# A change to a kernel

A Trainium2 kernel in Tile. Each change is traced through the code before it is run; then its result is given, and at the end why.

## The inputs

The reference program's inputs, by name, type and shape:

~~~text
x: float32 [16, 128, 1024]
ctx_4096: float32 [16, 128, 1024]
mask_SxS2_bk0: bool [128, 128]
L0_xattn_w_q: float32 [1024, 1024]
L0_xattn_w_k: float32 [256, 1024]
L0_xattn_w_v: float32 [256, 1024]
L0_xattn_w_out: float32 [1024, 1024]
L0_ffn_w12: float32 [2048, 1024]
L0_ffn_b12: float32 [2048]
L0_ffn_w3: float32 [1024, 1024]
L0_ffn_b3: float32 [1024]
~~~

## The kernel

This version passes the check below. Parts that the changes do not touch are left out, as marked.

~~~python
import itertools
from collections import deque
from contextlib import ExitStack
import concourse.bass as bass
import concourse.tile as tile
from concourse import mybir
from concourse.bass import ds, ts
from concourse.masks import make_identity
from concourse._compat import with_exitstack
F32 = mybir.dt.float32
U8 = mybir.dt.uint8
AF = mybir.ActivationFunctionType
ALU = mybir.AluOpType
AX = mybir.AxisListType
ENGINES = mybir.EngineType
PSUM = bass.MemoryType.PSUM
P = 128
D = 1024
KC = D // P
HC = KC // 2
B = 16
S = 128
G = 8
GH = 2
GL = 4
HPG = 4
DH = 32
KV = G * DH
NT = B // 2
# ... lines 30 to 42 left out
RIGHT = [
# ... lines 44 to 60 left out
NBLOCK, NPROD, LEAD = 8, 26, 10
class Stream:
    def __init__(self):
        self.work, self.debt = deque(), 0.0
    def add(self, *gens):
        self.work.extend(gens)
    def run(self, cost):
        self.debt += cost
        while self.work and self.debt > 0:
            gen = self.work[0]
            try:
                self.debt -= next(gen)
            except StopIteration:
                self.work.remove(gen)
        if not self.work:
            self.debt = 0.0
# ... lines 77 to 82 stand in the diff
        self.give(credit)
    def give(self, n):
        self.credit += n
        while self.work and self.work[0][0] <= self.credit:
            cost, fn = self.work.popleft()
            self.credit -= cost
            fn()
    def finish(self):
        self.give(100)
@with_exitstack
def xattn_ffn_kernel(
    ctx: ExitStack,
    tc: tile.TileContext,
    x: bass.AP,
    xT: bass.AP,
    ctxT: bass.AP,
    mask: bass.AP,
    wkv: bass.AP,
    wq: bass.AP,
    wq_rows: bass.AP,
    wo: bass.AP,
# ... lines 104 to 108 left out
):
    nc = tc.nc
    ctx.enter_context(tc.manual_schedule(engines={ENGINES.PE}))
# ... lines 112 to 116 left out
    def unit(shape, name):
        return units.tile([P, *shape], F32, tag="unit", name=name)
    def temp(shape, name):
        return temps.tile([P, *shape], F32, tag="tmp", name=name)
    def bank(name):
        return psum.tile([P, 512], F32, tag="ps", name=name)
# ... lines 123 to 126 left out
    keep = const.tile([P, S], U8, tag="keep", name="keep")
    drop = const.tile([P, S], F32, tag="drop", name="drop")
    b12_sb = const.tile([P, 2 * KC], F32, tag="b12", name="b12_sb")
    nc.scalar.preload_act_table_set("natural_log_exp_and_others")
    def load(src, shape, name, eng=nc.sync):
        t = unit(shape, name)
        eng.dma_start(t, src)
        return t
    def chain(ps, pairs, cost=0.87, start=True, stop=True):
        for i, (lhsT, rhs) in enumerate(pairs):
            nc.tensor.matmul(
                ps, lhsT, rhs, start=start and i == 0, stop=stop and i == len(pairs) - 1,
                skip_group_check=True,
            )
            yield cost
    def mean_var(xt, dst, name):
        st = small.tile([P, 2, nc.vector.BN_STATS_DIM], F32, tag="st", name=f"st_{name}")
        for h in range(2):
            nc.vector.bn_stats(st[:, h, :], xt[:, ts(h, 512)])
        mv = small.tile([P, 2], F32, tag="mv", name=f"mv_{name}")
        nc.vector.bn_aggr(mv, st)
        nc.vector.tensor_copy(dst, mv)
    def inv_std(mr, name):
        n = mr.shape[2]
        v, t = (small.tile([P, NT], F32, tag=f"inv_std{i}", name=f"is{i}_{name}", bufs=2)[:, :n] for i in range(2))
        y = mr[:, 1, :]
        nc.gpsimd.tensor_scalar(v, y, EPS, None, ALU.add)
        nc.scalar.activation(t, v, AF.Ln)
        nc.scalar.activation(y, t, AF.Exp, scale=-0.5)
        nc.gpsimd.tensor_mul(t, y, y)
        nc.gpsimd.tensor_mul(t, t, v)
        nc.gpsimd.tensor_scalar(t, t, -0.5, 1.5, ALU.mult, ALU.add)
        nc.gpsimd.tensor_mul(y, y, t)
    def seven_right(block, name, late):
        R, raw = {}, {}
        def blk(h, c):
            def fn():
                raw[h, c] = [block(2 * h + e, c) for e in range(2)]
                if (h, c) != (0, 1):
                    R[{(0, 0): 1, (1, 0): 2, (1, 1): 3}[h, c]] = raw[h, c]
            return 2, fn
        def diff(i, a, b, eng, out=None):
            def fn():
                t = out() if out else [unit([2, 512], f"{name}_T{i}_{e}") for e in range(2)]
                for e in range(2):
                    eng.tensor_sub(t[e], a()[e], b()[e])
                R[i] = t
            return (0 if out else 2), fn
        return R, [
            blk(0, 0), blk(0, 1),
            diff(5, lambda: raw[0, 1], lambda: raw[0, 0], nc.vector), blk(1, 1),
            diff(6, lambda: raw[1, 1], lambda: R[5], nc.vector), blk(1, 0),
            diff(7, lambda: raw[1, 1], lambda: raw[0, 1], late, out=lambda: raw[0, 1]),
            diff(4, lambda: raw[1, 0], lambda: R[6], late),
        ]
    def left_sums(*operands):
        made = []
        for ((A11, A12), (A21, A22)), name in operands:
            Sm = [unit([2, HC, P], f"{name}_S{i}") for i in range(2)]
            n = HC // len(A11)
            S1, S2, S3, S4 = ([Sm[i // 2][:, i % 2, ts(e, n)] for e in range(HC // n)] for i in range(4))
            made.append({1: A11, 2: A12, 3: S4, 4: A22, 5: S1, 6: S2, 7: S3, "A21": A21})
        for op, out, a, b in (("+", 5, "A21", 4), ("-", 6, 5, 1), ("-", 7, 1, "A21"), ("-", 3, 2, 6)):
            for A in made:
                for e in range(len(A[out])):
                    put(nc.gpsimd, A[out][e], A[a][e], op, A[b][e])
        return made
    def product(A, R, i):
        chunks = [piece[:, c, :] for piece in A[i] for c in range(piece.shape[1])]
        return [(chunk, R[i][c // 2][:, c % 2, :]) for c, chunk in enumerate(chunks)]
    def seven(A, R, name, done, hook=lambda j: None, order=(1, 5, 6, 2, 7, 3, 4)):
        banks = {}
        parted = order[1] == 2
        for j, i in enumerate(order):
            k = {2: 2 if parted else 1, 3: 5, 4: 7}.get(i, i)
            if i == k:
                banks[k] = bank(f"{name}_b{k}")
            yield from chain(banks[k], product(A, R, i), start=i == k, stop=parted and i == 1 or i not in (1, 5, 7))
            if i == 1:
                p1 = temp([512], f"{name}_p1")
                nc.scalar.copy(p1, banks[1])
            if i == 6:
                u1 = temp([512], f"{name}_u1")
                nc.vector.tensor_add(u1, banks[6], p1)
                u3 = temp([512], f"{name}_u3")
                nc.vector.tensor_add(u3, banks[5], u1)
            if i == 2:
                done((0, 0), p1 if parted else None, banks[k])
            if i == 7:
                done((1, 1), u3, banks[7])
            if i == 3:
                done((0, 1), u1, banks[5])
            if i == 4:
                done((1, 0), u1, banks[7])
            hook(j + 1)
    def put(eng, out, a, op, b):
        (eng.tensor_add if op == "+" else eng.tensor_sub)(out, a, b)
    class Right:
        def __init__(self, block, name):
            self.v, self.block, self.name = {}, block, name
            self.order = []
            for r in (r for _, r, _, _ in PRODUCTS):
                self.need(r)
        def need(self, r):
            if r in self.order:
                return
            if r >= NBLOCK:
                a, _, b = RIGHT[r - NBLOCK]
                self.need(a)
                self.need(b)
            self.order.append(r)
        def advance(self, count):
            for r in self.order[len(self.v) : max(count, 0)]:
# ... lines 240 to 243 left out
                self.v[r] = unit([2, 512], f"{self.name}_R{r}")
                put(nc.vector, self.v[r], self.v[a], op, self.v[b])
    class Left:
        def __init__(self, blocks, name):
            self.v, self.name = list(blocks), name
        def advance(self, due):
            while (i := len(self.v) - 16) < len(LEFT) and LEFT_DUE[i] <= due:
                if i % 4 == 0:
                    self.group = unit([4, 2, P], f"{self.name}_L{i // 4}")
                a, op, b = LEFT[i]
                t = self.group[:, i % 4]
                put(nc.vector, t, self.v[a], op, self.v[b])
                self.v.append(t)
    def bilinear(A, R, name, hook, direct):
        sign = {n: -1 if n in NEGATIVE else 1 for _, _, _, n in PRODUCTS if n is not None}
        left = {n: len(TERMS.get(n, ())) + (n in sign) for n in {*sign, *TERMS}}
        banks, have = {}, {}
        def term(n, t, s, psum=False, own=False):
# ... lines 262 to 268 left out
            (a, sa, keep), b, sb = have.pop(n), t, s
            out = a if keep else temp([512], f"{name}_n{n}")
            if sa == sb:
                nc.vector.tensor_add(out, b, a)
            elif sa > 0:
# ... lines 274 to 277 left out
            if left[n] == 0:
                value(n, *have.pop(n)[:2])
# ... lines 280 to 284 left out
        def evict(n, ps):
            if n in TERMS and (n in have or n < NBLOCK):
                term(n, ps, sign[n], psum=True)
                return
            t = temp([512], f"{name}_c{n}")
            nc.scalar.copy(t, ps)
            if n in TERMS:
                term(n, t, sign[n], own=True)
            else:
                value(n, t, sign[n])
        for i, (l, r, k, n) in enumerate(PRODUCTS):
            start = k not in banks
            if start:
                banks[k] = bank(f"{name}_b{k}")
            stop = not any(k == p[2] for p in PRODUCTS[i + 1 :])
            yield from chain(banks[k], [(A.v[l][:, c, :], R.v[r][:, c, :]) for c in range(2)], start=start, stop=stop)
            if n is not None and (n in TERMS or any(n == m for t in TERMS.values() for m, _ in t)):
                evict(n, banks[k])
# ... lines 303 to 309 stand in the diff
    def tick():
        for item in list(later):
            item[0] -= 1
            if item[0] <= 0:
                later.remove(item)
                stream.work.appendleft(item[1])
    def load_xs(t):
        xs[t] = load(x[t], [D], f"xs_{t}")
    def stats(t):
        mean_var(xs.pop(t), mr[t // NT][:, :, t % NT], f"a{t}")
    def turn_V(T, c, r, t):
        pt = bank(f"vt_{T}_{c}_{r}").rearrange("p (t k) -> p t k", t=4)
        for i in range(4):
            nc.tensor.transpose(pt[:, i, :], t[:, ts(i, S)], ident)
            yield 0.17
        if (T, c) not in V:
            V[T, c] = unit([4, KV], f"V_{T}_{c}")
        nc.scalar.copy(V[T, c][:, :, ts(r, P)], pt)
    def key_home(T, c, r):
# ... lines 329 to 338 stand in the diff
    def centre(i):
        ws, rows = raw_q[i], rows_in.pop(i)
        total = small.tile([P, 4], F32, tag="wm_sum", name=f"wm_sum_{i}", bufs=2)
        spread = temp([HC, P], f"wm_{i}")
        for r in range(4):
            nc.scalar.activation(rows[r], rows[r], AF.Identity, accum_out=total[:, r : r + 1])
            nc.scalar.activation(spread[:, r], ident, AF.Identity, scale=total[:, r : r + 1])
        yield 0.0
        ps = bank(f"wm_{i}").rearrange("p (r f) -> p r f", r=HC)
        nc.tensor.matmul(ps, mean_of, spread, start=True, stop=True)
# ... lines 349 to 408 stand in the diff
        T, (c, i) = t // NT, divmod(t % NT, 4)
        toks, rstd = ts(i, S), mr[T][:, 1, t % NT : t % NT + 1]
        ps = [bank(f"s_{t}_{gh}_{gl}").rearrange("p (h k) -> p h k", h=HPG) for gl in range(GL)]
        for j in range(HPG):
# ... lines 413 to 419 stand in the diff
        for two in range(2):
            nmax = small.tile([P, 2, HPG], F32, tag="nmax", name=f"nmax_{t}_{gh}_{two}")
            for e in range(2):
                s = ps[2 * two + e]
                nc.vector.scalar_tensor_tensor(
                    s, s, rstd, drop.unsqueeze(1).to_broadcast([P, HPG, S]), ALU.mult, ALU.add,
                )
                nc.vector.tensor_reduce(nmax[:, e], s, AX.X, ALU.max, negate=True)
            total = small.tile([P, 2, HPG], F32, tag="sum", name=f"sum_{t}_{gh}_{two}")
            for e in range(2):
                gl = 2 * two + e
                p = temp([HPG, S], f"p_{t}_{gh}_{gl}")
                for j in range(HPG):
                    nc.scalar.activation(
                        p[:, j, :], ps[gl][:, j, :], AF.Exp, bias=nmax[:, e, j : j + 1],
                        accum_out=total[:, e, j : j + 1],
                    )
                numbers.append(p)
            inv = small.tile([P, 2, HPG], F32, tag="inv", name=f"inv_{t}_{gh}_{two}")
            nc.vector.reciprocal(inv, total)
            for e in range(2):
                p = numbers[2 * two + e]
                nc.gpsimd.tensor_mul(p, p, inv[:, e].unsqueeze(2).to_broadcast([P, HPG, S]))
        return numbers
    def flip(bt, gh, gl, p):
        pt = bank(f"pt_{bt}_{gh}_{gl}").rearrange("p (h k) -> p h k", h=HPG)
        for j in range(HPG):
            nc.tensor.transpose(pt[:, j, :], p[:, j, :], ident)
        pT = temp([HPG, S], f"pT_{bt}_{gh}_{gl}")
        nc.vector.tensor_copy(pT, pt)
        return pT
    def values(t, gh, pTs):
        T, (c, i) = t // NT, divmod(t % NT, 4)
        if gh == 0:
            OT[t] = unit([KC, S], f"OT_{t}")
        o = bank(f"o_{t}_{gh}").rearrange("p (h k) -> p h k", h=HPG)
        for gl in range(GL):
            nc.tensor.matmul(
                o[ds(gl * DH, DH), :, :], V[T, c][:, i, ts(gh * GL + gl, DH)], pTs[gl],
                start=True, stop=True,
            )
        nc.scalar.copy(OT[t][:, ts(gh, HPG), :], o)
        if gh == GH - 1 and t < B - 2:
            spilled[t] = tc.dram_tile([P, KC, S], F32, name=f"OT_dram_{t}")
            nc.sync.dma_start(spilled[t], OT.pop(t))
    x1_dram, xn_dram, xnT = {}, {}, {}
    def load_pair(r):
        for t in (2 * r, 2 * r + 1):
            if t in spilled:
# ... lines 469 to 474 stand in the diff
    def into(xp):
        def done(rc, s, ps):
            part = xp[rc[0]][:, ts(rc[1], 512)]
            if s is not None:
                nc.gpsimd.tensor_add(part, part, s)
# ... lines 480 to 491 stand in the diff
                next(after["norm"])
            if r == B // 2 - 1:
                follow(-1, j)
        yield from seven(left_in.pop(r), wo_R, f"O{r}", into(xp), hook)
        after[r] = xp
    after, last = {}, {}
    def settle(*rs, on=None):
        n = 2 * len(rs)
        xs = [xp for r in rs for xp in after.pop(r)]
        mf = small.tile([P, 3, 4], F32, tag="mrf", name=f"mr_f{rs[0]}", bufs=4)[:, :, :n]
        for i in range(n):
            mean_var(xs[i], mf[:, :2, i], f"f{rs[0]}_{i}")
            yield
        inv_std(mf, f"f{rs[0]}")
        if on is nc.scalar:
            nc.vector.scalar_tensor_tensor(mf[:, 2, :], mf[:, 0, :], -1.0, mf[:, 1, :], ALU.mult, ALU.mult)
        for i in range(n):
            t = 2 * rs[0] + i
            xn = unit([D], f"xn_{t}")
            mean, rstd, shift = (mf[:, e, i : i + 1] for e in range(3))
            if on is nc.scalar:
# ... lines 513 to 515 left out
            xn_dram[t] = tc.dram_tile([P, D], F32, name=f"xn_dram_{t}")
            nc.sync.dma_start(xn_dram[t], xn)
            if t >= NT:
                nc.vector.tensor_add(xs[i], xs[i], last["b3"])
            x1_dram[t] = tc.dram_tile([P, D], F32, name=f"x1_dram_{t}")
            nc.sync.dma_start(x1_dram[t], xs[i])
            yield
    xn_in = {}
    def load_xn(t):
        xn_in[t] = load(xn_dram[t], [D], f"xnr_{t}")
    def turn(t):
        col, j = divmod(t, 4)
        if j == 0:
            for q in range(4):
                xnT[q, col] = unit([2, 512], f"xnT_{q}_{col}")
        xn = xn_in.pop(t)
        for h in range(2):
            pt = bank(f"xt_{t}_{h}").rearrange("p (c k) -> p c k", c=HC)
            for c in range(HC):
                nc.tensor.transpose(pt[:, c, :], xn[:, ts(h * HC + c, P)], ident)
                yield 0.17
            for i in range(2):
# ... lines 538 to 549 stand in the diff
        load_c(nc.sync, 0, 0, slice(0, 1))
        load_w(nc.scalar, 0, 0)
        load_c(nc.scalar, 0, 0, slice(1, 2))
        load_w(nc.sync, 1, 0)
        load_c(nc.sync, 1, 0)
        load_w(nc.sync, 2, 0)
        load_c(nc.scalar, 2, 0)
        load_w(nc.sync, 3, 0)
        load_c(nc.scalar, 3, 0)
        for q in range(4):
            load_w(nc.sync, q, 1)
        for q, c in ((0, 1), (1, 1), (2, 1), (3, 1)):
            load_c(nc.sync if q % 2 else nc.scalar, q, c)
        nc.sync.dma_start(b12_sb, b12)
        nc.sync.dma_start(keep, mask)
    warm = bank("warm")
    for _ in range(6):
        nc.tensor.matmul(warm[:, :P], mean_of, mean_of, start=True, stop=True)
    raw_q[0] = [load(wq[0, q], [4, 2, P], f"wq_0_{q}") for q in range(4)]
    load_rows(0)
    def loader(src, name):
        return lambda q, c: load(src[q, c], [2, 512], f"{name}_{q}_{c}")
    ctx_R, ctx_work = zip(*(
# ... lines 573 to 618 stand in the diff
            for g in list(live):
                for _ in range(n):
                    try:
                        yield next(g)
                    except StopIteration:
# ... lines 624 to 647 stand in the diff
            stream.run(share * 0.15)
            pTs = []
            for gl in range(GL):
                if pending is not None:
                    pTs.append(flip(*pending[:2], gl, pending[2][gl]))
                stream.run(share * 0.15)
            if pending is not None:
                ready = (*pending[:2], pTs)
            pending = (t, gh, p)
        if T == 0:
            stream.finish()
    stream.run(3.0)
    values(*ready)
    stream.run(5.0)
    pTs = []
    for gl in range(GL):
        pTs.append(flip(*pending[:2], gl, pending[2][gl]))
        stream.run(2.5)
    stream.finish()
    values(*pending[:2], pTs)
    plan = {}
    def at(n, j, fn, *args):
        plan.setdefault((max(n, -1), j if n >= -1 else 1), []).append((fn, args))
    def follow(n, j):
# ... lines 672 to 679 stand in the diff
    X, XI = {}, {}
    def outer_right(i, h, c):
        B11, B12, B21, B22 = (xnT.get((2 * K + h, 2 * C + c)) for K in range(2) for C in range(2))
        x = X.setdefault(i, {})
        if i == 5:
            x[h, c] = B11
            nc.vector.tensor_sub(B11, B12, B11)
        elif i == 6:
            x[h, c] = unit([2, 512], f"X6_{h}_{c}")
            nc.vector.tensor_sub(x[h, c], B22, X[5][h, c])
        elif i == 7:
            x[h, c] = B12
            nc.vector.tensor_sub(B12, B22, B12)
        elif i == 4:
            x[h, c] = B21
            nc.vector.tensor_sub(B21, B21, X[6][h, c])
        else:
            x[h, c] = {1: B11, 2: B21, 3: B22}[i]
    def inner_right(i, k):
        x, r = X[i], XI.setdefault(i, {})
# ... lines 700 to 702 left out
        a, b = {5: (x[0, 1], x[0, 0]), 6: (x[1, 1], r.get(5)), 7: (x[1, 1], x[0, 1]), 4: (x[1, 0], r.get(6))}[k]
        r[k] = x[0, 1] if k == 7 and i in (7, 4) else unit([2, 512], f"X{i}_T{k}")
        nc.vector.tensor_sub(r[k], a, b)
    quarter, outer, inner, S_dram = {}, {}, {}, {}
    def load_quarter(g, R, K):
        quarter[g, R, K] = load(w12[g, R, K], [2, 2, 2, P], f"w_{g}_{R}{K}")
    def outer_sum(g, i):
        w = {(R, K): quarter.get((g, R, K)) for R in range(2) for K in range(2)}
        out, x, op, y = {
            5: (w[1, 1], w[1, 0], "+", w[1, 1]), 6: (w[0, 0], outer.get((g, 5)), "-", w[0, 0]),
            3: (outer.get((g, 6)), w[0, 1], "-", outer.get((g, 6))), 7: (w[1, 0], w[0, 0], "-", w[1, 0]),
        }[i]
        put(nc.vector if i == 5 else nc.gpsimd, out, x, op, y)
        outer[g, i] = out
    def keep_sum(g, i):
        S_dram[g, i] = tc.dram_tile([P, 2, 2, 2, P], F32, name=f"S{i}_dram_{g}")
        nc.sync.dma_start(S_dram[g, i], outer[g, i])
    def load_sum(g, i):
        outer[g, i] = load(S_dram[g, i], [2, 2, 2, P], f"S{i}r_{g}")
    def inner_left(g, i, k):
# ... lines 723 to 725 left out
        A11, A12, A21, A22 = (s[:, h, r] for r in range(2) for h in range(2))
        if k == 1:
            inner[g, i] = {1: [A11], 2: [A12], 4: [A22], "unit": unit([4, 2, P], f"L{i}_{g}")}
            return
        A = inner[g, i]
        op, a, b, e = {
            5: ("+", A21, A22, 0), 6: ("-", None, A11, 1), 7: ("-", A11, A21, 2), 3: ("-", A12, None, 3),
        }[k]
        out = A["unit"][:, e]
        a, b = (A[5][0], b) if k == 6 else (a, A[6][0]) if k == 3 else (a, b)
        put(nc.gpsimd, out, a, op, b)
        A[k] = [out]
    results, sums_dram = {}, {}
    def hold(g, i):
        results[g, i] = [unit([2, 512], f"M{i}_{g}_{r}") for r in range(2)]
    def store(g, i, s):
        sums_dram[g, s] = [tc.dram_tile([P, 2, 512], F32, name=f"{s}{r}_dram_{g}") for r in range(2)]
        for r in range(2):
            nc.sync.dma_start(sums_dram[g, s][r], results[g, i][r])
    def fetch(g, s):
        results[g, s.lower()] = [load(sums_dram[g, s][r], [2, 512], f"{s}r_{g}_{r}") for r in range(2)]
    def gather(g, to, frm):
        for r in range(2):
            out, x = ((sums_dram if k in ("U", "V") else results)[g, k][r] for k in (to, frm))
            nc.gpsimd.dma_start(out, x, accum_op=ALU.add)
    def gates(g, k, R, C):
        x = results[g, k]
        m = 2 * g + R
        nc.scalar.activation(x[0], x[0], AF.Silu, bias=b12_sb[:, m : m + 1])
    def gated(g, k, R, C):
        x = results[g, k]
        m = 2 * g + R
        nc.vector.scalar_tensor_tensor(x[1], x[1], b12_sb[:, KC + m : KC + m + 1], x[0], ALU.add, ALU.mult)
        for c in range(2):
            nc.sync.dma_start(hT_dram[2 * C + c][m], x[1][:, c])
    def step(n):
        g, i = STEPS[n]
        def done(rc, s, ps):
            dst, u, v = (results[g, k][rc[0]][:, rc[1]] if (g, k) in results else None for k in (i, "u", "v"))
            if dst is None:
                nc.vector.tensor_add(u, u, ps)
                if s is not None:
                    nc.vector.tensor_add(u, u, s)
                return
            if s is None:
                nc.scalar.copy(dst, ps)
            else:
                nc.vector.tensor_add(dst, s, ps)
            if i == 5:
                nc.vector.tensor_add(v, v, ps if s is None else dst)
        yield from seven(
            inner.pop((g, i)), {k: [t] for k, t in XI[i].items()}, f"F{n}", done, lambda j: follow(n, j), INNER
        )
    def finish(n, *args, late=1):
        at(n, late, gates, *args)
        at(n, late + 2, gated, *args)
    for n, (g, i) in enumerate(STEPS):
        if i in (1, 2, 4):
            at(n - 2, 2, load_quarter, g, i // 2 // 2, (i + 1) // 3)
        elif i != 3:
            at(n - 2, 2, load_sum, g, i)
        for e, k in enumerate((1, 5, 6, 7, 3)):
            at(n - 1, 3 + e, inner_left, g, i, k)
        if i == 1:
            for e, (R, K) in enumerate(((1, 0), (1, 1), (0, 0))):
                at(n + 1, 4 + e, load_quarter, g, R, K)
# ... lines 792 to 821 left out
    def made(i, blocks, sums):
        for (n, j), hc in zip(blocks, ((0, 0), (0, 1), (1, 1), (1, 0))):
# ... lines 824 to 836 left out
    made(4, [quiet(n, 1)[0] for n in range(11, 15)], sums(*(quiet(n, 1)[0] for n in range(19, 23))))
    A, x1_in = {}, {}
# ... lines 839 to 847 left out
        A[k] = Left([raw[q][:, :, ts(i, P)] for i in range(4) for q in range(4)], f"A{k}")
# ... lines 849 to 855 left out
    def summed(k):
# ... lines 857 to 862 left out
        def hook(i):
            if k >= 2 and i < 4:
                add_b3(k, i)
            follow(N + (26 * k + i) // 7, (26 * k + i) % 7 + 1)
            if k == 0:
                w3_R.advance(i + 22)
            A[k].advance(i + LEAD)
            if k < 3:
                if i == 22:
                    load_x1(k + 1)
                if i == 15:
                    load_left(k + 1)
                if i > 15:
                    A[k + 1].advance(i + LEAD - NPROD)
# ... lines 877 to 890 left out
    for t, when in zip(range(8, B), ((-1, 5), (-1, 6), (0, 3), (0, 6), (1, 3), (1, 6), (2, 3), (2, 6))):
# ... lines 892 to 896 left out
        for _ in range(2 if i < 8 else 0):
# ... lines 898 to 913 left out
    with tc.manual_schedule(engines={ENGINES.PE, ENGINES.DVE, ENGINES.Activation, ENGINES.Pool, ENGINES.SP}):
# ... lines 915 to 927 left out
def kernel(**inputs):
# ... lines 929 to 932 left out
    wq, wo = a["L0_xattn_w_q"], a["L0_xattn_w_out"]
    wq = wq.reshape(GH, GL, HPG, DH, D).transpose(0, 2, 1, 3, 4).reshape(D, D)
    wo = wo.reshape(D, GH, GL, HPG, DH).transpose(0, 1, 3, 2, 4).reshape(D, D)
    wkv = np.concatenate([a["L0_xattn_w_k"], a["L0_xattn_w_v"]], axis=0)
    w12 = a["L0_ffn_w12"].reshape(2, 4, 2, P, 2, 2, 2, P).transpose(1, 2, 4, 7, 5, 0, 6, 3)
    xT, ctxT = (
# ... lines 939 to 955 left out
    arrays, args = {}, []
    for name, v in ins.items():
        v = np.ascontiguousarray(v)
        arrays[f"in_{name}_dram"] = v
        args.append(
            nc.dram_tensor(f"in_{name}_dram", v.shape, mybir.dt.from_np(v.dtype), kind="ExternalInput").ap()
        )
    args.append(nc.dram_tensor("out_0_dram", (B, S, D), F32, kind="ExternalOutput").ap())
# ... lines 964 to 967 left out
~~~

## The check

Each version is built for the chip and then run in the instruction-level simulator with its race detector on. The run must end, and the outputs must be finite and agree with the reference within bounds. A version can fail by a data race, a semaphore race, a deadlock, NaN or inf, wrong values, a read of memory that it has not written, or a refusal by the build. The simulator fills memory that was never written with NaN and refuses most reads of bytes that still belong to an earlier tile. Tile gives a tile its slot at its first write; tiles of one tag take their slots in the order in which the code first writes them, while other ready work may be reordered; a deadlock over slots is found when the kernel is built.

## Change 1, to the kernel above

~~~diff
--- before.py
+++ after.py
@@ -77,6 +77,11 @@
     def finish(self):
         while self.work:
             self.run(1e9)
+class Pieces:
+    def __init__(self, made):
+        self.made = made
+    def __getitem__(self, k):
+        return [self.made[k]]
 class Feed:
     def __init__(self, work, credit):
         self.work, self.credit = deque(work), 0
@@ -303,7 +308,6 @@
             hook(i)
     KT, V, QT = {}, {}, {}
     mr = [const.tile([P, 2, NT], F32, tag=f"mr{T}", name=f"mr_{T}") for T in range(2)]
-    wq_dram = [tc.dram_tile([P, 2, KC, P], F32, name=f"wq_dram_{m}") for m in range(4)]
     later, xs = [], {}
     def soon(n, gen):
         later.append([n, gen])
@@ -329,10 +333,6 @@
         if (T, c) not in KT:
             KT[T, c] = unit([GH, 512], f"K_{T}_{c}")
         return KT[T, c][:, r, :]
-    def query_home(T, c, m):
-        if (T, c, m // 2) not in QT:
-            QT[T, c, m // 2] = unit([2, 512], f"Q_{T}_{c}_{m // 2}")
-        return QT[T, c, m // 2][:, m % 2, :]
     rows_in = {}
     def load_rows(i):
         rows_in[i] = [load(wq_rows[4 * i + r], [D], f"wqr_{i}_{r}") for r in range(4)]
@@ -349,60 +349,209 @@
         for q in range(4):
             for c in range(2):
                 nc.vector.scalar_tensor_tensor(ws[q][:, :, c], ws[q][:, :, c], QSCALE, ps, ALU.mult, ALU.subtract)
+        yield 0.87
+    qplan = {}
+    def q_at(n, j, fn, *args):
+        qplan.setdefault((n, j), []).append((fn, args))
+    def q_follow(n, j):
+        for fn, args in qplan.pop((n, j), ()):
+            fn(*args)
+    OUTER = (1, 2, 3, 6, 5, 7, 4)
+    INNER = (1, 5, 6, 7, 2, 3, 4)
+    Q_STEPS = [(g, i) for i in OUTER for g in range(2)]
+    xq, Y, YI = {}, {}, {}
+    def load_xq(K, C, h, c):
+        xq[2 * K + h, 2 * C + c] = load(xT[C][2 * K + h, c], [2, 512], f"xq_{2 * K + h}_{2 * C + c}")
+    def q_outer_right(i, h, c):
+        B11, B12, B21, B22 = (xq.get((2 * K + h, 2 * C + c)) for K in range(2) for C in range(2))
+        y = Y.setdefault(i, {})
+        if i in (1, 2, 3):
+            y[h, c] = {1: B11, 2: B21, 3: B22}[i]
+            return
+        out, x, z = {
+            5: (B11, B12, B11), 6: (None, B22, Y.get(5, {}).get((h, c))), 7: (B12, B22, B12),
+            4: (B21, B21, Y.get(6, {}).get((h, c))),
+        }[i]
+        y[h, c] = out if out is not None else unit([2, 512], f"Y6_{h}_{c}")
+        nc.vector.tensor_sub(y[h, c], x, z)
+    def q_inner_right(i, k):
+        y, r = Y[i], YI.setdefault(i, {})
+        for e, hc in ((1, (0, 0)), (2, (1, 0)), (3, (1, 1))):
+            r.setdefault(e, y[hc])
+        a, b = {5: (y[0, 1], y[0, 0]), 6: (y[1, 1], r.get(5)), 7: (y[1, 1], y[0, 1]), 4: (y[1, 0], r.get(6))}[k]
+        r[k] = y[0, 1] if k == 7 and i in (7, 4) else unit([2, 512], f"Y{i}_T{k}")
+        nc.vector.tensor_sub(r[k], a, b)
+    q_left, q_inner, q_dram = {}, {}, {}
+    def q_part(g, R, K):
+        return [raw_q[g][2 * K + h][:, ts(R, 2)] for h in range(2)]
+    def q_outer_left(g):
+        A11, A12, A21, A22 = (q_part(g, R, K) for R in range(2) for K in range(2))
+        S = {k: unit([2, 2, 2, P], f"QS{k}_{g}") for k in (5, 6, 7, 3)}
+        for k, a, op, b in (
+            (5, A21, "+", A22), (6, S[5], "-", A11), (3, A12, "-", S[6]), (7, A11, "-", A21),
+        ):
             for h in range(2):
-                nc.sync.dma_start(wq_dram[2 * i + h][:, :, ts(q, 2), :], ws[q][:, ts(h, 2)])
-        yield 0.87
+                x, z = (t[:, h] if t in (S[5], S[6]) else t[h] for t in (a, b))
+                put(nc.gpsimd, S[k][:, h], x, op, z)
+        for k in (2, 3, 6, 5, 7, 4):
+            t = q_dram[g, k] = tc.dram_tile([P, 2, 2, 2, P], F32, name=f"QS{k}_dram_{g}")
+            if k in S:
+                nc.sync.dma_start(t, S[k])
+            else:
+                for h in range(2):
+                    nc.sync.dma_start(t[:, h], {2: A12, 4: A22}[k][h])
+    def q_load_left(g, i):
+        t = load(q_dram[g, i], [2, 2, 2, P], f"QL_{g}_{i}")
+        q_left[g, i] = [t[:, h] for h in range(2)]
+    def q_inner_left(g, i, k):
+        if i == 1:
+            q_left[g, i] = q_part(g, 0, 0)
+        A11, A12, A21, A22 = (q_left[g, i][h][:, r] for r in range(2) for h in range(2))
+        if k == 1:
+            q_inner[g, i] = {1: [A11], 2: [A12], 4: [A22], "unit": unit([4, 2, P], f"QI{i}_{g}")}
+            return
+        A = q_inner[g, i]
+        op, a, b, e = {
+            5: ("+", A21, A22, 0), 6: ("-", None, A11, 1), 7: ("-", A11, A21, 2), 3: ("-", A12, None, 3),
+        }[k]
+        a, b = (A[5][0], b) if k == 6 else (a, A[6][0]) if k == 3 else (a, b)
+        A[k] = [A["unit"][:, e]]
+        put(nc.gpsimd, A[k][0], a, op, b)
+    q_sum, q_sum_dram, q_out = {}, {}, {}
+    def q_hold(g, i):
+        q_sum[g, i] = [unit([2, 512], f"QM{i}_{g}_{r}") for r in range(2)]
+    def q_store(g, i, to):
+        q_sum_dram[g, to] = [tc.dram_tile([P, 2, 512], F32, name=f"Q{to}{r}_dram_{g}") for r in range(2)]
+        for r in range(2):
+            nc.sync.dma_start(q_sum_dram[g, to][r], q_sum[g, i][r])
+    def q_fetch(g, frm):
+        q_sum[g, frm.lower()] = [load(q_sum_dram[g, frm][r], [2, 512], f"Q{frm}r_{g}_{r}") for r in range(2)]
+    def q_gather(g, to, frm):
+        for r in range(2):
+            o, x = ((q_sum_dram if k in ("U", "V") else q_sum)[g, k][r] for k in (to, frm))
+            nc.gpsimd.dma_start(o, x, accum_op=ALU.add)
+    def q_final(g, k, R, T):
+        for r in range(2):
+            m = 4 * g + 2 * R + r
+            t = q_out[T, m] = tc.dram_tile([P, 2, 512], F32, name=f"Q_dram_{T}_{m}")
+            nc.sync.dma_start(t, q_sum[g, k][r])
+    def q_home(T, m):
+        QT[T, m] = load(q_out[T, m], [2, 512], f"Q_{T}_{m}")
+    def q_stay(g, k, R):
+        for r in range(2):
+            QT[0, 4 * g + 2 * R + r] = q_sum[g, k][r]
+    def q_step(n):
+        g, i = Q_STEPS[n]
+        def done(rc, s, ps):
+            dst, u, v = (q_sum[g, k][rc[0]][:, rc[1]] if (g, k) in q_sum else None for k in (i, "u", "v"))
+            if dst is None:
+                nc.vector.tensor_add(u, u, ps)
+                if s is not None:
+                    nc.vector.tensor_add(u, u, s)
+                return
+            if s is None:
+                nc.scalar.copy(dst, ps)
+            else:
+                nc.vector.tensor_add(dst, s, ps)
+            if i == 5:
+                nc.vector.tensor_add(v, v, ps if s is None else dst)
+        def hook(j):
+            tick()
+            q_follow(n, j)
+        yield from seven(
+            q_inner.pop((g, i)), Pieces(YI[i]), f"Q{n}", done, hook, INNER
+        )
+    def q_stats(t):
+        stats(t)
+        if t % NT == NT - 1:
+            inv_std(mr[t // NT], f"a{t // NT}")
+    def q_plans():
+        for n, (g, i) in enumerate(Q_STEPS):
+            if i != 1:
+                q_at(n - 2, 3, q_load_left, g, i)
+            for e, k in enumerate((1, 5, 6, 7, 3)):
+                q_at(n - 1, 3 + e if n else min(5 + e // 2, 7), q_inner_left, g, i, k)
+            if i in (1, 2, 3, 5):
+                q_at(n - 1, 6 if n else 7, q_hold, g, i)
+            if i == 1:
+                q_at(0 if g else -1, 7, q_outer_left, g)
+                q_at(n + 1, 2, q_store, g, i, "U")
+            if i == 2:
+                q_at(n + 1, 2, q_gather, g, 2, "U")
+                q_at(n + 2, 3, q_final, g, 2, 0, 0)
+            if i == 3:
+                q_at(n + 1, 2, q_store, g, i, "V")
+            if i == 6:
+                q_at(n - 2, 4, q_fetch, g, "U")
+                q_at(n + 1, 2, q_gather, g, "V", "u")
+            if i == 5:
+                q_at(n - 1, 6, q_fetch, g, "V")
+                q_at(n + 1, 2, q_final, g, "v", 0, 1)
+            if i == 7:
+                q_at(n + 1, 2, q_gather, g, 5, "u")
+                q_at(n + 2, 7, q_final, g, 5, 1, 1)
+            if i == 4:
+                q_at(n, 7, q_stay, g, "u", 1)
+        for e, (K, C) in enumerate(((0, 0), (1, 0), (1, 1), (0, 1))):
+            for f, (h, c) in enumerate(((0, 0), (0, 1), (1, 1), (1, 0))):
+                when = ((-1, 3 + (f + 1) // 2), (0, 1 + f), (0, 5 + f // 2), (1, 2 + f))[e]
+                q_at(*when, load_xq, K, C, h, c)
+        for i, hcs, ks in (
+            (1, [(-1, 5)] * 4, ((-1, 6), (-1, 6), (-1, 7), (0, 1))),
+            (2, [(0, 6)] * 4, ((0, 7), (1, 1), (1, 2), (1, 7))),
+            (5, [(2, 1), (2, 2), (3, 1), (3, 2)], ((6, 7), (7, 1), (7, 2), (7, 7))),
+            (3, [(2, 6)] * 4, ((2, 7), (3, 4), (3, 7), (4, 4))),
+            (6, [(4, 1), (4, 2), (4, 7), (5, 1)], ((5, 2), (5, 7), (6, 1), (6, 2))),
+            (7, [(8, 1), (8, 2), (8, 7), (9, 1)], ((9, 2), (9, 7), (10, 1), (10, 2))),
+            (4, [(10, 7), (11, 1), (11, 2), (11, 4)], ((11, 7), (12, 1), (12, 2), (12, 4))),
+        ):
+            for when, hc in zip(hcs, ((0, 0), (0, 1), (1, 1), (1, 0))):
+                q_at(*when, q_outer_right, i, *hc)
+            for when, k in zip(ks, (5, 6, 7, 4)):
+                q_at(*when, q_inner_right, i, k)
+        for t in range(NT):
+            q_at(t + 2, 1, load_xs, t)
+            q_at(t + 3, 4, q_stats, t)
+        for m in (0, 1, 4, 5):
+            q_at(12, 1 + m, q_home, 0, m)
+        for j in range(1, 8):
+            q_at(11, j, feed_ctx)
+            q_at(12, j, feed_ctx)
+            q_at(13, j, feed_ctx)
+    def feed_ctx():
+        if "ctx_1" not in feeds:
+            feeds["ctx_1"] = Feed(ctx_work[1], 0)
+        feeds["ctx_1"].give(1)
     left7, raw7, raw_q = {}, {}, {}
-    def load_left7(T, k):
-        if k < 2:
-            raw7[T, 0] = raw7[T, 1] = [load(wkv[q], [4, 2, P], f"wkv_{T}_{q}") for q in range(4)]
-        elif T == 1:
-            raw7[T, k] = [load(wq_dram[k - 2][:, i], [KC, P], f"wq_1_{k}_{i}") for i in range(2)]
-        else:
-            raw7[T, k] = raw_q[(k - 2) // 2]
+    def load_left7(T):
+        raw7[T] = [load(wkv[q], [4, 2, P], f"wkv_{T}_{q}") for q in range(4)]
     def sums_left7(T, *ks):
         operands = []
         for k in ks:
-            t = raw7.pop((T, k))
-            if T == 1 and k >= 2:
-                As = [[[t[r][:, ts(h, HC)]] for h in range(2)] for r in range(2)]
-            else:
-                blk = lambda r: 2 * r + k if k < 2 else 2 * (k % 2) + r
-                As = [[[t[2 * h + e][:, blk(r)] for e in range(2)] for h in range(2)] for r in range(2)]
+            As = [[[raw7[T][2 * h + e][:, 2 * r + k] for e in range(2)] for h in range(2)] for r in range(2)]
             operands.append((As, f"A7_{T}_{k}"))
         for k, A in zip(ks, left_sums(*operands)):
             left7[T, k] = A
     def seven_round(T, k, R):
         def done(rc, s, ps):
             r, c = rc
-            if k == 1:
-                dst = temp([512], f"vT_{T}_{c}_{r}")
-            else:
-                dst = key_home(T, c, r) if k == 0 else query_home(T, c, 2 * (k - 2) + r)
+            dst = temp([512], f"vT_{T}_{c}_{r}") if k else key_home(T, c, r)
             if s is None:
                 nc.scalar.copy(dst, ps)
             else:
                 nc.vector.tensor_add(dst, s, ps)
-            if k == 1:
+            if k:
                 soon(3, turn_V(T, c, r, dst))
         def hook(j):
             tick()
-            if 1 <= k < 5 or (T, k) == (1, 0):
-                if j == 2 and k + 1 >= 2:
-                    load_left7(T, k + 1)
-                if j == 4 and (T, k) != (0, 1):
-                    sums_left7(T, k + 1)
-            first = 0 if T else 2
-            if first <= k < first + 4:
-                t = NT * T + 2 * (k - first)
-                if j in (1, 3):
-                    load_xs(t + j // 2)
-                if j in (4, 6):
-                    stats(t + j // 2 - 2)
-                if k == first + 3 and j == 7:
-                    inv_std(mr[T], f"a{T}")
+            if (T, k, j) == (1, 0, 4):
+                sums_left7(1, 1)
+            if T == 1 and j in (1, 3):
+                load_xs(NT + 2 * k + j // 2)
+            if T == 1 and j in (4, 6):
+                q_stats(NT + 2 * k + j // 2 - 2)
             transition(T, k, j)
-        order = (1, 2, 5, 6, 7, 3, 4) if T == 0 and k < 2 else (1, 5, 6, 2, 7, 3, 4)
+        order = (1, 5, 6, 2, 7, 3, 4) if T else (1, 2, 5, 6, 7, 3, 4)
         yield from seven(left7.pop((T, k)), R, f"Q7_{T}_{k}", done, hook, order)
     OT, spilled = {}, {}
     def scores(t, gh):
@@ -413,7 +562,7 @@
             for gl in range(GL):
                 rows = ds(gl * DH, DH)
                 nc.tensor.matmul(
-                    ps[gl][:, j, :], QT[T, c, gh * 2 + j // 2][rows, j % 2, toks], KT[T, c][rows, gh, toks],
+                    ps[gl][:, j, :], QT[T, gh * HPG + j][rows, c, toks], KT[T, c][rows, gh, toks],
                     start=True, stop=True,
                 )
         numbers = []
@@ -469,6 +618,7 @@
                 OT[t] = load(spilled[t], [KC, S], f"OTr_{t}")
         pair_in[r] = [load(x[t], [D], f"xp_{t}") for t in (2 * r, 2 * r + 1)]
     pair_in, left_in = {}, {}
+    EARLY = 6
     def left_O(r):
         A = [OT.pop(t) for t in (2 * r, 2 * r + 1)]
         left_in[r], = left_sums(([[[A[t][:, ts(h, HC), :]] for h in range(2)] for t in range(2)], f"O{r}"))
@@ -480,12 +630,19 @@
             nc.vector.tensor_add(part, part, ps)
         return done
     def O_round(r):
-        if r + 1 < B // 2:
+        if EARLY <= r < B // 2 - 1:
             load_pair(r + 1)
         xp = pair_in.pop(r)
         def hook(j):
-            if j == 5 and r + 1 < B // 2:
+            tick()
+            if j == 3 and r < EARLY:
+                load_pair(r + 1)
+            if j == (6 if r < EARLY else 5) and r + 1 < B // 2:
                 left_O(r + 1)
+            if r < 2 and j in (1, 3):
+                load_xs(NT + 4 + 2 * r + j // 2)
+            if r < 2 and j in (4, 6):
+                q_stats(NT + 4 + 2 * r + j // 2 - 2)
             if r == 4 and j == 1:
                 after["norm"] = settle(0, 1)
             if r == 4 and j <= 4 or r == 5 and j in (1, 3, 5, 6):
@@ -538,12 +695,12 @@
                 nc.scalar.copy(xnT[2 * h + i, col][:, :, ts(j, P)], pt[:, ts(i, 2), :])
     stream = Stream()
     pre = {}
-    raw7[0, 0] = raw7[0, 1] = [unit([4, 2, P], f"wkv_0_{q}") for q in range(4)]
+    raw7[0] = [unit([4, 2, P], f"wkv_0_{q}") for q in range(4)]
     for c in range(2):
         for q in range(4):
             pre[q, c] = unit([2, 512], f"ctx_0_{q}_{c}")
     def load_w(eng, q, r):
-        eng.dma_start(raw7[0, 0][q][:, ts(r, 2)], wkv[q][:, ts(r, 2)])
+        eng.dma_start(raw7[0][q][:, ts(r, 2)], wkv[q][:, ts(r, 2)])
     def load_c(eng, q, c, e=slice(0, 2)):
         eng.dma_start(pre[q, c][:, e], ctxT[0, q, c][:, e])
     with tc.manual_schedule(engines={ENGINES.PE, ENGINES.SP, ENGINES.Activation}):
@@ -573,46 +730,37 @@
         seven_right((lambda q, c: pre[q, c]) if T == 0 else loader(ctxT[T], "ctx_1"), f"ctx_{T}", eng)
         for T, eng in enumerate((nc.vector, nc.gpsimd))
     ))
-    x_R, x_work = zip(*(
-        seven_right(loader(xT[T], f"xT_{T}"), f"xT_{T}", eng) for T, eng in enumerate((nc.vector, nc.gpsimd))
-    ))
     wo_R, wo_work = seven_right(loader(wo, "wo"), "wo", nc.gpsimd)
-    ctx_work[1].insert(1, (4, lambda: load_left7(1, 0)))
+    ctx_work[1].insert(1, (4, lambda: load_left7(1)))
     ctx_work[1].insert(4, (2, lambda: sums_left7(1, 0)))
     wo_work.insert(5, (4, lambda: load_pair(0)))
     wo_work.insert(6, (2, lambda: left_O(0)))
     feeds, making = {}, {}
     def transition(T, k, j):
-        if k == 1:
-            if j == (1 if T else 4):
-                feeds[T] = Feed(x_work[T], 0 if T else 2)
-            if T in feeds:
-                feeds[T].give(2)
-            if j == 7:
-                feeds[T].finish()
-        if k == 5:
-            if j == 1:
-                feeds[T] = Feed(wo_work if T else ctx_work[1], 2 if T else 8)
-            feeds[T].give(2)
-            if j == 7:
-                feeds[T].finish()
         if (T, k, j) == (0, 1, 2):
             Feed(ctx_work[0][6:], 100)
-        if T == 0 and k in (1, 2):
-            i = k - 1
-            if k == 1 and j == 7:
+        if (T, k) == (0, 1):
+            if j == 3:
+                making[0] = centre(0)
+                next(making[0])
+            if j == 4:
+                stream.work.appendleft(making[0])
+            if j == 5:
+                raw_q[1] = [load(wq[1, q], [4, 2, P], f"wq_1_{q}") for q in range(4)]
+            if j == 6:
                 load_rows(1)
-            if k == 1 and j == 7:
+            if j == 7:
                 nc.vector.tensor_scalar(drop, keep, 0.0, DROPPED, ALU.is_equal, ALU.mult)
-            if k == 1 and j == 6:
-                raw_q[1] = [load(wq[1, q], [4, 2, P], f"wq_1_{q}") for q in range(4)]
-            if j == 3:
-                making[i] = centre(i)
-                next(making[i])
-            if j == 5:
-                stream.work.appendleft(making[i])
-            if k == 1 and j == 6:
-                sums_left7(0, 2)
+                making[1] = centre(1)
+                next(making[1])
+                q_at(0, 3, lambda: stream.work.appendleft(making[1]))
+            q_follow(-1, j)
+        if (T, k) == (1, 1):
+            if j == 1:
+                feeds["wo"] = Feed(wo_work, 2)
+            feeds["wo"].give(2)
+            if j == 7:
+                feeds["wo"].finish()
     def in_turn(a, b, n):
         live = [a, b]
         while live:
@@ -624,24 +772,30 @@
                         live.remove(g)
                         break
     with tc.manual_schedule(engines={ENGINES.PE, ENGINES.DVE}):
+        q_plans()
         Feed(ctx_work[0][:6], 100)
         sums_left7(0, 0, 1)
         stream.add(in_turn(seven_round(0, 0, ctx_R[0]), seven_round(0, 1, ctx_R[0]), 1))
         stream.finish()
-    stream.add(*(seven_round(0, k, x_R[0]) for k in range(2, 6)))
-    stream.finish()
+    with tc.manual_schedule(engines={ENGINES.PE, ENGINES.DVE, ENGINES.Activation, ENGINES.Pool, ENGINES.SP}):
+        stream.add(*(q_step(n) for n in range(len(Q_STEPS))))
+        stream.finish()
+    feeds["ctx_1"].finish()
     pending = ready = None
-    EARLY = 6
     for T in range(2):
         if T == 0:
-            stream.add(*(seven_round(1, k, ctx_R[1] if k < 2 else x_R[1]) for k in range(6)))
-            share = 147.0 / NT / GH
+            stream.add(*(seven_round(1, k, ctx_R[1]) for k in range(2)))
+            stream.add(*(O_round(r) for r in range(2)))
+            share = 98.0 / NT / GH
         else:
-            stream.add(*(O_round(r) for r in range(EARLY)))
-            share = (24.1 * EARLY - 18.0) / NT / GH
+            stream.add(*(O_round(r) for r in range(2, EARLY)))
+            share = (24.1 * (EARLY - 2) - 12.0) / NT / GH
         for i in range(NT * GH):
             t, gh = T * NT + i // GH, i % GH
             p = scores(t, gh)
+            if (t, gh) in ((NT - 1, 0), (NT - 1, 1)):
+                for m in range(HPG):
+                    q_home(1, gh * HPG + m)
             stream.run(share * 0.25)
             if ready is not None:
                 values(*ready)
@@ -672,8 +826,6 @@
         for fn, args in plan.pop((n, j), ()):
             fn(*args)
     NG = 4
-    OUTER = (1, 2, 3, 6, 5, 7, 4)
-    INNER = (1, 5, 6, 7, 2, 3, 4)
     STEPS = [(g, i) for i in OUTER for g in range(NG)]
     first = {i: NG * e for e, i in enumerate(OUTER)}
     hT_dram = [tc.dram_tile([KC, P, 512], F32, name=f"hT_dram_{c}") for c in range(4)]
~~~

### Trace

1. Hunks in order.
   - `Pieces` wraps `made[k]` in a list, for `product`.
   - `wq_dram` and `query_home` go.
   - `centre` loses its stores to DRAM.
   - A two-level seven-product plan for the queries appears (`Q_STEPS`, 14 steps). It uses `unit` slots, DRAM tiles `QS*`, `QU/QV` and `Q_dram`, and accumulating Pool DMAs.
   - `load_left7`, `sums_left7` and `seven_round` shrink to k = 0, 1.
   - `scores` reads `QT[T, gh*HPG+j][rows, c, toks]`.
   - `O_round` uses `EARLY` and takes over some loads and stats.
   - `raw7[0]` is re-keyed, and `transition`, the main section and `share` are rewritten. `OUTER`/`INNER` move up.

2. Algebra of `q_outer_left`. S5 = A21+A22, S6 = S5−A11, S3 = A12−S6, S7 = A11−A21. The old `outer_sum` gives 7 as `w[1,0] - w[0,0]`, which is A21−A11, and `inner_left` has `7: ("-", A11, A21, 2)`. With right 7 = B22−B12, the standard form is (A11−A21)(B22−B12), so the new sign fits if `w[1,0]` is a differently indexed block. `q_part(g, R, K)` is unpacked for R outer, K inner, so A11=(0,0), A12=(0,1), A21=(1,0), A22=(1,1). In the old `w[R,K]`, 5 is A22+A21, 6 is `w00 - S5`, hence A11−S5, 3 is S6+... with op "-": `w01 - ...`; its operand tuple is (out, x, op, y) = (S6, w01, "-", S6)? As printed, `3: (outer6, w[0,1], "-", outer6)` writes S3 into S6's place. There 6 is printed as `w[0,0], outer5, "-", w[0,0]`, so S5−A11. And 7 is out=`w[1,0]`, x=`w[0,0]`, y=`w[1,0]`: A11−A21. Both agree with the new code.

3. The test `t in (S[5], S[6])` compares tiles with `in`. It evaluates when k=5 with t a list (`A21`) against tiles: a list is compared by `==` with a tile, false unless the tile class overloads it. For t = S[5], identity matches first. The tile's `__eq__` is not shown. It indexes `t[:, h]` for tiles and `t[h]` for lists, so the shapes are [P,2,2... ]: `unit([2,2,2,P])` gives [P,2,2,2,P]; `[:, h]` is [P,2,2,P]. `raw_q` tiles are [P,4,2,P], and `[:, ts(R,2)]` is [P,2,2,P]. They match.

4. Inner left. `q_left[g,i][h][:, r]` is [P,2,P], and the comprehension orders r outer, h inner: A11=(r0,h0), A12=(r0,h1), A21=(r1,h0), A22=(r1,h1). Each list element has two chunks, so `product` makes chunks 0..1 and reads `R[i][c//2][:, c%2, :]`, that is `R[i][0][:, c, :]`. `Pieces` returns `[made[k]]` and so supplies R[i][0]. Two matmuls per product.

5. Recombination over OUTER (1,2,3,6,5,7,4), hold for 1, 2, 3, 5. Block (0,0)=M1+M2: `q_gather(g,2,"U")` adds U (M1) into M2, then `q_final(g,2,0,0)`. u = U = M1, and step 6 adds M6 into u through `dst is None`, so u1 = M1+M6. `q_gather(g,"V","u")` adds u1 into DRAM V (M3): V = M3+u1. `q_fetch(g,"V")` gives v. In step 5, dst = M5 and v += M5, giving M1+M6+M3+M5 = (0,1). Step 7 adds M7 to u: u2 = u1+M7. `q_gather(g,5,"u")` adds u to M5: M5+u2 = (1,1). Step 4 adds M4 (right = B21−X6) to u for (1,0). With X6 = B22−X5, this is B21−B22+B12−B11, and A22 times it adds A22·(B21−...). The sign holds as in the passing FFN, whose 4 has the same form.

6. Do the accumulating DMA and neighbouring accesses order? U is stored to DRAM at (n+1,2), and gathered by `q_gather(g,2,"U")` later, in a Pool DMA reading DRAM tiles. They are Tile tiles, so RAW edges give semaphores. `q_final` reads `q_sum[g,2]` after the gather writes it, likewise tracked.

7. Plan timing: which keys are actually fired? `q_follow(-1, j)` runs in `transition` for (0,1), j 1..7. `q_follow(n,j)` runs for n 0..13, j 1..7. Keys checked: `q_at(n-2, 3, q_load_left, g, i)` for i=2: n=2,3 gives 0,1. But `q_outer_left(g)`, which fills `q_dram`, is at (-1,7) for g=0 and (0,7) for g=1. n=2 (g0) loads at (0,3), after (-1,7); n=3 (g1) loads at (1,3), after (0,7). `q_inner_left` for n=0 goes at (-1, min(5+e//2,7)) : j 5,5,6,6,7; n=1 at (0,3..7), reading A of raw_q[1].
   Within (-1,7) the order of insertion matters. n=0's entries: e=4 (k=3) at 7, then `q_hold` at 7, then `q_outer_left(0)`. Nothing conflicts.

8. `centre(0)` writes `ws` in stream work put at (0,1) j=4 by `appendleft`. `run` takes `gen = self.work[0]` each turn, so centre(0) finishes its remaining body before the rounds go on, and `q_inner_left(0,1,…)` at j=5 reads centred weights in program order. `stream.work.remove(gen)` removes by identity. The j=4 hook runs inside the `in_turn` generator, whose next yield comes first; k=0 and k=1 interleave by one, and centre is taken at the next loop. For centre(1): `next` at j=7, then `q_at(0,3, appendleft)`. `q_inner_left(1,1,k)` for k=1 at (0,3) only slices and allocates; k=5 at (0,4) reads. Centre(1) is drained between the (0,3) hook and (0,4): after the hook the seven generator yields and `run` picks work[0] = centre(1). Correct order.

9. Late keys. Step 7 = n 10,11: gather at (11,2),(12,2); `q_final(g,5,1,1)` at (n+2,7) = (12,7) and (13,7), fired. Step 4 = n 12,13: `q_stay` at (12,7),(13,7), fired. Step 5 = n 8,9: `q_final(g,"v",0,1)` at (9,2),(10,2). Step 2 = n 2,3: final at (4,3),(5,3). `q_home(0,m)` at (12,1+m) for m = 0,1,4,5 : j 1,2,5,6. q_out[0,0..1] is from g=0 R=0, and 4,5 from g=1 R=0: both exist. m=2,3,6,7 for T=0 come from `q_stay` with R=1: 4g+2+r = 2,3,6,7. Complete. For T=1: `q_final(g,"v",0,1)` gives m=0,1,4,5, and (g,5,1,1) gives 2,3,6,7; `q_home(1, …)` runs at t=7 with gh 0 and 1. `scores` for t=8 then finds all eight.

10. Order of `q_fetch` against its sources: U is stored at (n+1,2), n=0,1, so (1,2),(2,2). `q_gather(g,2,"U")` is at (3,2),(4,2). `q_fetch(g,"U")` for n=6,7 is at (4,4),(5,4). V is stored at (5,2),(6,2), gathered at (7,2),(8,2) and fetched at (7,6),(8,6). u stays until step 4. `done` for i=5 sees v, since (8,·) runs after (7,6). But step 6's `done` has (g,6) not in `q_sum`, so u adds; v is computed from `(g,"v")`, unused. Fine.

11. Right sums. For i=5 (in place, B11 := B12−B11) at (2,1),(2,2),(3,1),(3,2): B11 is still read by step-1 products (n=0,1) as Y[1], emitted earlier, so the overwrite waits. Inner of i=1 leaves y[0,1] alone, since only 7 and 4 reuse it. i=6 at (4,1).. uses Y[5] and B22; step 3 (n=4,5) still reads B22 unchanged. i=7 writes B12 := B22−B12 at (8,1).. after i=5 used B12. i=4 writes B21 from Y[6] at (10,7).., and Y[2] was used at n=2,3. For i=7 with k=7, r[7] = y[0,1] is overwritten at (10,1), before k=4 at (10,2), which reads y[1,0] and r[6]. Steps at n=10 use Y[7]: order in INNER is (1,5,6,7,2,3,4), product 7 is 4th, and product 4 last. Is `YI[7]` made before step 10 starts? Its keys (9,2),(9,7),(10,1),(10,2) run before products 7 and 4 of n=10. `Pieces(YI[i])` is evaluated at generator start: YI[7] exists by (9,2). For i=1: (-1,6),(-1,6),(-1,7),(0,1): k=5,6,7,4. Good. For i=2: (0,7),(1,1),.. fine. i=4 (n=12): (11,7),(12,1),(12,2),(12,4): before product 7 (4th, after j=3) and 4 (7th).

12. xq loads: the (1,1) block at (0,5..6), used for Y[3] at (2,6); the (1,0) block at (0,1..4), used at (0,6); the (0,1) block at (1,2..5), used by i=5 at (2,1). Insertion order at (-1,5): loads (f=3 gives 3+2=5) were inserted earlier than `q_outer_right(1)`. Good.

13. Slots. `units` bufs is in omitted lines, so a total cannot be formed. The Q phase places all five engines by hand, and the slot order is code order; a deadlock needs a live count above the pool. The live set mid-phase, in 4 KiB slots, near n=6: 16 xq, about 4 Y6, up to 4+4 YI, raw_q now dead, q_left up to 3, QI 2, xs up to 2, sums 2–4 per group. With KT 2, V 2 and sums that is about 40.

14. `q_plans()` and `q_stats` in the Q phase: `load_xs(t)` at (t+2,1), stats at (t+3,4) up to (10,4); `inv_std(mr[0])` then. For T=1, rounds k=0,1 load 8..11 and O rounds r=0,1 load 12..15, with inv_std at t=15, inside the T=0 loop before T=1's `scores`. `O_round` r=0,1 needs `pair_in[0]` and `left_O(0)` from `wo_work`, finished at (1,1,7). `left_O(0)` needs OT[0], OT[1]: `load_pair` reloads from `spilled`, set by `values` for t=0,1. The two k rounds cost 49 each of a share 98, so by the time k=1 runs, roughly a quarter to half of the 16 iterations have passed.
    Two rounds at 2×(7×4×0.87)=48.7; iteration budget 6.1 each, so `load_pair(0)` at credit during k=1 (from cost 24.4) comes at iteration 4–8. `values` lags by two, so t=0 (iterations 0,1) is done in iteration 3 and t=1 (2,3) in iteration 5. wo_work costs: credit 2+2j against 2+2+2+2+2 then 4, so `load_pair(0)` needs credit 14, at j=6: cost about 24.4+20.9 = 45, iteration 7. OK. O_round(0) at j=3 loads pair 1, t=2,3: cost 48.7+10.4 = 59, iteration 9; t=3 is done in iteration 9 (iterations 6,7 plus two), and `values(*ready)` runs after 25% of the share. 59.2/6.125 = 9.66 iterations, so about two thirds into iteration 9, after `values(3,1)`. Close, and it holds. O_round(1) at j=3 loads pair 2, t=4,5: 48.7+24.4+10.4 = 83.5, iteration 13.6; t=5 done in iteration 13. The `left_O(2)` pop follows. Round r=2 in T=1, budget (24.1·4−12)/16 = 5.27: j=3 at 10.4, iteration 17.98, t=6,7 done by iteration 17. Holds.

15. Weighing: the plan's keys, algebra, and tile-tracked DMAs close. Left open are the unseen pool count and `units` pressure during the fully manual phase. The riskiest new access is the Pool accumulate into `q_sum_dram[g,"V"]`, closed by the tracked `q_store` before it and `q_fetch` after it. A pass is forecast; a slot deadlock is the main remaining risk.

Verdict before the run: it passes the check (chance of passing: 66 in 100).

### Result

The version passed the check. It also gave the right result on a Trainium2 chip.

## Why change 1 passed

A near version read memory that it had not written, or went out of bounds:

~~~text
RuntimeError: Attempt to read data for sbuf tensor V_1_0_2109 (id: 413) accessed memory that's potentially conflicting with
  - A7_1_1_S0_1488 (line 123, id: 306)
~~~

From that version to this one:

~~~diff
--- before.py
+++ after.py
@@ -635,4 +635,5 @@
         xp = pair_in.pop(r)
         def hook(j):
+            tick()
             if j == 3 and r < EARLY:
                 load_pair(r + 1)
~~~

The weakest point is the tail of the value transposes. `soon(3, turn_V(T, c, r, dst))` queues each one, and `tick` releases it after three hooks.

For T = 1 the last `seven_round` is k = 1, in order (1, 5, 6, 2, 7, 3, 4). Its four `done` calls come just before hooks 4, 5, 6 and 7. Hooks 6 and 7 release the first two. The entries for (r, c) = (0, 1) and (1, 0) still need one and two ticks when the round ends. Earlier, k = 2 to 5 supplied them; this change removes those rounds, and `O_round` follows instead.

`tick()` in the `O_round` hook closes the gap: hooks 1 and 2 of round 0 put the two transposes at the front of `stream.work`, inside the T = 0 loop and before `values` reads `V[1, c]`. T = 0's leftovers are covered by `tick()` in `q_step`'s hook.

The near version differs only by that line, and its message fits: half of `V_1_0` (r = 1) was never written, so its bytes still belonged to `A7_1_1_S0`. Half of V[1, 1] (r = 0) would be missing too; the message does not name it. The deciding rule comes from the code (a queued generator runs only if ticks reach it) and from the check's refusal to read an earlier tile's bytes.

The trace in hindsight. The forecast was right. Its reasons missed the real risk: no step follows `later`, `tick` or `turn_V`, and step 14 reads `O_round` without its `tick()`.

Step 2: "`w[1,0] - w[0,0]`" and "6 is `w00 - S5`" are false; the code gives w[0,0] − w[1,0] and S5 − w[0,0], as that step's end says. Step 14: "The two k rounds cost 49 each" is false; each costs 24.4, together 48.7. Its "59" omits four `turn_V` at 0.68: about 61.9, iteration 10.1, still after `values(3,1)`. Its "83.5" omits the same four: about 86.2, iteration 14.1, still after `values(5,1)`.

Step 3 left tile equality unshown; step 13 rested on the unseen pool count. The pass settles both for this build.

To carry over. When a change removes rounds that also advanced a queue of deferred work, count the ticks that each last entry still needs and find the hook that now supplies them before the first read of its result.
